# A change to a kernel

A Trainium2 kernel in raw Bass. Each change is traced through the code before it is run; then its result is given, and at the end why.

## The inputs

From the reference program:

~~~python
kernel_name = 'mk_gnn_resnorm_d4_gnn_r8_a44f54'
~~~

The reference program's inputs, by name, type and shape:

~~~text
x: float32 [6250, 128]
src: int32 [206250]
dst: int32 [206250]
edge_attr_64: float32 [206250, 64]
L0_gnn_W1: float32 [320, 128]
L0_gnn_b1: float32 [128]
L0_gnn_W2: float32 [128, 128]
L0_gnn_b2: float32 [128]
L0_gnn_U1: float32 [256, 128]
L0_gnn_c1: float32 [128]
L0_gnn_U2: float32 [128, 128]
L0_gnn_c2: float32 [128]
L0_gnn_gamma: float32 [128]
L0_gnn_beta: float32 [128]
L1_gnn_W: float32 [128, 128]
L1_gnn_att_src: float32 [4, 32]
L1_gnn_att_dst: float32 [4, 32]
L1_gnn_gat_bias: float32 [128]
L1_gnn_skip_W: float32 [128, 128]
L1_gnn_skip_b: float32 [128]
L1_gnn_ln_g: float32 [128]
L1_gnn_ln_b: float32 [128]
L2_gnn_W_src: float32 [128, 128]
L2_gnn_b_src: float32 [128]
L2_gnn_W_dst: float32 [128, 128]
L2_gnn_b_dst: float32 [128]
L2_gnn_W_val: float32 [128, 128]
L2_gnn_b_val: float32 [128]
L2_gnn_attn_l: float32 [4, 32]
L2_gnn_attn_r: float32 [4, 32]
L3_gnn_W: float32 [128, 128]
L3_gnn_att_src: float32 [8, 16]
L3_gnn_att_dst: float32 [8, 16]
L3_gnn_bias: float32 [128]
L3_gnn_gamma: float32 [128]
L3_gnn_beta: float32 [128]
~~~

## The kernel

This version passes the check below. Parts that the changes do not touch are left out, as marked.

~~~python
import concourse.bass as bass
from concourse import mybir
from contextlib import ExitStack
def gnn_program(nc, A, out):
    fp32 = mybir.dt.float32
    i32 = mybir.dt.int32
    ALU = mybir.AluOpType
    ACT = mybir.ActivationFunctionType
    AX = mybir.AxisListType
    P = 128
    N = out.shape[0]
    ED = A["edge_attr_64"].shape[0]
    K = A["src"].shape[2]
    CH = A["src"].shape[0]
    TILES = K * CH
    PAIRS = CH // 2
    GR = -(-K // 2)
    NP = A["x_cols"].shape[1]
    Q = 4
    BLK = Q * P
    NS = NP // BLK
    H, F = 8, 16
    FW = F + 1
    MW = H * FW
    SW = MW + H
    RW = SW + H
    JH = H * K
    S1 = K + 1
    NB = N // 64 + 1
    NBLK = -(-N // P)
    QN = [min(Q, NBLK - Q * s) for s in range(NS)]
    BATCH = [(0, 4), (4, 8), (8, 12), (12, K)]
    HALF = 8
    BIG = float(2 ** 100)
    SLOPE = 0.2
    EPS_LN = 1e-5
    PIECES = 4
    PIECE = TILES // PIECES
    JOIN = 2 * H * S1 + 2 * JH
    ctx = ExitStack()
    with ctx:
        def sb(name, shape, dt=fp32):
            return ctx.enter_context(nc.sbuf_tensor(name, shape, dt))
        counters = []
        def sem(name, counter=False):
            s = ctx.enter_context(nc.semaphore(name))
            if counter:
                counters.append(s)
            return s
        def chunk_sem(name):
            return sem(name, counter=True)
        def dram(name, shape, dt=fp32):
            return nc.dram_tensor(name, shape, dt, kind="Internal").ap()
# ... lines 54 to 60 left out
        G = sb("G", [P, 2, K, SW])
# ... lines 62 to 67 left out
        EF = HALF * P
        shared = sb("shared", [P, NB * P + 2 * EF])
        btab = shared[:, 0:NB * P].rearrange("p (j f) -> p j f", j=NB)
        ef = shared[:, NB * P:NB * P + 2 * EF].rearrange("p (b n) -> p b n", b=2)
        taken = [0]
        def part(n):
            o = taken[0]
            taken[0] += n
            return shared[:, o:o + n]
# ... lines 77 to 96 left out
        s_hid = part(2 * BLK).rearrange("p (r n) -> p r n", r=2)
        assert taken[0] <= NB * P + 2 * EF
        taken[0] = some_at
        NH = NBLK * H
# ... lines 101 to 103 left out
        own_rows = part(3 * Q * MW).rearrange("p (r q n) -> p r q n", r=3, q=Q)
        assert taken[0] <= NB * P + 2 * EF
        scratch = msg[:, :, :, :].rearrange("p b k n -> p (b k n)")
        gflat = G[:, :, :, :].rearrange("p b k n -> p (b k n)")
        mflat = memb[:, :, :].rearrange("p b n -> p (b n)")
        tflat = membT[:, :, :].rearrange("p k n -> p (k n)")
        def ring(flat, at, count, width=BLK):
            return flat[:, at:at + count * width].rearrange("p (r n) -> p r n", r=count)
        s_r, s_y, s_t = (ring(gflat, 2 * k * BLK, 2) for k in range(3))
        tab = ring(scratch, 0, 2, Q * RW).rearrange("p r (q n) -> p r q n", q=Q)
        s_new = ring(scratch, 2 * Q * RW, 3)
        s_x, s_base = ring(mflat, 0, 3), ring(mflat, 3 * BLK, 2)
        s_xb = ring(tflat, 0, 3)
        assert 2 * Q * RW + 3 * BLK <= 2 * K * SW and 5 * BLK <= 2 * K * P and 3 * BLK <= K * P
        def rowsof(a):
            return a.rearrange("p (q f) -> p q f", f=P)
        stats = sb("stats", [P, Q, 6])
        mv = sb("mv", [P, 2, 2, Q, 2])
        varn = sb("varn", [P, 2, 2, Q])
        rstd = sb("rstd", [P, 2, 2, Q])
        shift = sb("shift", [P, 2, 2, Q])
        minus_half = sb("minus_half", [P, Q])
        bnst = sb("bnst", [P, NS, 6])
        bnmv = sb("bnmv", [P, 2])
        bnsc = sb("bnsc", [P, 3])
        ident = sb("ident", [P, P])
        ones = sb("ones", [P, P])
        iota = sb("iota", [P, P])
        head8 = sb("head8", [P, H])
        head4 = sb("head4", [P, H])
        w1e = sb("w1e", [P, P])
        w2u = sb("w2u", [P, P])
        u1 = sb("u1", [P, 2, P])
        u2 = sb("u2", [P, P])
        wsk = sb("wsk", [P, P])
        wext = sb("wext", [P, 3, RW])
        atts = sb("atts", [P, 6, H])
        reps = sb("reps", [P, 6, P])
        biasrep = sb("biasrep", [P, 3, RW])
        b2_u1 = sb("b2_u1", [1, P])
        COL = {n: k for k, n in enumerate(
            ["L0_gnn_c1", "L0_gnn_b2", "L3_gnn_bias", "L3_gnn_gamma", "L3_gnn_beta", "L1_gnn_att_src",
             "L1_gnn_att_dst", "L2_gnn_attn_l", "L2_gnn_attn_r", "L3_gnn_att_src", "L3_gnn_att_dst",
             "L2_gnn_b_src", "L2_gnn_b_dst"])}
        REP = ["L0_gnn_gamma", "L1_gnn_ln_g", "L0_gnn_c2", "L1_gnn_gat_bias", "L0_gnn_beta", "L1_gnn_ln_b"]
        cols = sb("cols", [P, len(COL)])
        def col(name):
            return cols[:, COL[name]:COL[name] + 1]
        acc_flat = acc[:, :, :].rearrange("p w n -> p (w n)")
        TE = K * P + 1
        t_int = acc_flat[0:CH, 0:TE].bitcast(i32)
        t_flt = acc_flat[0:CH, TE:2 * TE]
        t_marks = acc_flat[0:CH, 2 * TE:2 * TE + 3 * K * P].rearrange("p (m n) -> p m n", m=3)
        TO = 2 * TE + 3 * K * P
        t_dst = acc_flat[:, TO:TO + TILES].bitcast(i32)
        TJ = TO + TILES
        t_join = acc_flat[0:CH, TJ:TJ + JOIN]
        t_small = acc_flat[0:CH, TJ + JOIN:TJ + JOIN + 8 * S1].rearrange("p (m k) -> p m k", m=8)
        TW = TJ + JOIN + 8 * S1
        t_skip = acc_flat[:, TW:TW + P]
        SO = 4 * BLK
# ... lines 165 to 171 left out
        ps = ctx.enter_context(nc.psum_tensor("ps", [P, 8, BLK], fp32))
# ... lines 173 to 189 left out
        gather_paced = sem("gather_paced")
        built = sem("constants_built")
        cleared = sem("weights_cleared")
        spread_in = sem("spread_weights_loaded")
# ... lines 194 to 227 left out
        fac_out, fac_spread, fac_used = (chunk_sem(f"factor_{w}") for w in ("turned", "spread", "applied"))
        max_first, max_ready, softened = chunk_sem("maxima_with_carry"), chunk_sem("maxima_ready"), chunk_sem("scores_softened")
        diff_ready, wgt_ready, wgt_turned = chunk_sem("differences_ready"), chunk_sem("weights_ready"), chunk_sem("weights_turned")
        maxf_ready, maxf_turned, maxf_kept = (chunk_sem(f"first_maxima_{w}") for w in ("ready", "turned", "kept"))
        row_clear = sem("run_slots_cleared")
        x_in = [sem(f"n_rows_loaded{r}") for r in range(3)]
        own_in = [sem(f"n_own_rows_loaded{r}") for r in range(3)]
        xnew_stored = [sem(f"n_new_rows_stored{r}") for r in range(3)]
        stored = [sem(f"n_table_rows_stored{r}") for r in range(2)]
        n_counts, n_some_out, n_some_in, n_some_row = (sem(f"n0_{w}") for w in (
            "counts", "flags_turned", "flags_kept", "flags_in_a_row"))
        n_agg, n_aggT_out, n_aggT_in, n_hid_out, n_hid_in = (sem(f"n0_{w}") for w in (
            "means", "means_turned", "means_kept", "hidden_out", "hidden"))
        n_dm, n_w, n_sel = (sem(f"n1_{w}") for w in ("differences", "weights", "shares"))
        n_upd, n_base, n_xb, n_read = (sem(f"n_{w}") for w in ("update_out", "base_ready", "residual_ready", "rows_read"))
        n_var, n_rstd, n_shift = ([sem(f"n_{w}{k}") for k in range(2)] for w in ("variance", "deviation", "shift"))
        n_y, n_xnew, n_newT, n_kept = (sem(f"n_{w}") for w in ("inner_ready", "new_rows", "turned", "turned_kept"))
        n_tab_out, n_tab_in, n_adt = (sem(f"n_{w}") for w in ("table_out", "table_ready", "target_scores_kept"))
        nvec, pvec = sem("node_vector_step"), sem("node_pool_step")
        b_feat, b_in = sem("b_feature"), sem("b_kept")
        bn_var, bn_rstd, bn_ready = sem("batch_variance"), sem("batch_deviation"), sem("batch_statistics")
        f_relu, f_res = sem("f_relu"), sem("f_residual")
        block = ctx.enter_context(nc.Block())
        N_LOADS = 13 + len(COL) + len(REP)
        N_BUILT = 10
        XP = [0, 3, 6, 9, NS]
        STEP_TABLES, STEP_ATT = 11, 12
        INNER, OUTER = 2 * NS, 3 * NS
        SLOTS = range(-3, NS + 4)
        PART = 4
        def at(t, late):
            return t - late if 0 <= t - late < NS else None
        def cols_of(s):
            return slice(s * BLK, s * BLK + QN[s] * P)
        def even(s, a, b):
            return acc[:, 8 * s + 1:8 * s + 2 * QN[s]:2, a:b]
        def odd_low(s, a, b):
            return acc[0:64, 8 * s:8 * s + 2 * QN[s] - 1:2, a:b]
        def odd_high(s, a, b):
            return acc[64:P, 8 * s + 2:8 * s + 2 * QN[s] + 1:2, a:b]
        PARTS = [(0, PART * Q), (PART * Q, NBLK)]
        def shares(m, s):
            return sel[:, m, s * Q * H:(s * Q + QN[s]) * H].rearrange("p (q h) -> p q h", h=H)
        def ring_uses(g, count):
            return g // count
        def past(l, c):
            return 2 + CH * l + c
        def gpast(l, c):
            return 2 + CH * (l - 1) + c
        @block.sync
        def _(sp):
            n_in = [0]
            def load(dst, src, s=loaded):
                sp.dma_start(dst, src).then_inc(s, 16)
                n_in[0] += s is loaded
            for k in range(4):
                d = slice(XP[k] * BLK, XP[k + 1] * BLK)
                load(xT[:, d], A["x_cols"][:, d], x_loaded[k])
                if k == 0:
                    for h in range(2):
                        load(w1[:, h, :], A["L0_gnn_W1"][h * P:(h + 1) * P, :], first_loaded)
                    load(b1rep, A["L0_gnn_b1"].rearrange("(o n) -> o n", o=1).to_broadcast([P, P]), first_loaded)
                    load(t_dst, A["dst_cols"], first_loaded)
            load(t_int, A["dst_rows"])
            for counter in counters:
                sp.sem_inc(counter, 1)
            def load_indices(l, c, b):
                sp.dma_start(idx[:, b, :], A["src"][bass.ds(c, 1), :, :]
                             .rearrange("o p k -> p (o k)")).then_inc(idx_loaded[b], 16)
            def load_edge_features(c, b):
                t0 = c * (K * P)
                sp.dma_start(ef[0:ED, b, :], A["edge_attr_64"][:, bass.ds(t0, EF)]).then_inc(ef_loaded[b], 16)
                sp.dma_start(ef[ED:2 * ED, b, 0:K * P - EF],
                             A["edge_attr_64"][:, bass.ds(t0 + EF, K * P - EF)]).then_inc(ef_loaded[b], 16)
            for b in range(2):
                load_indices(0, b, b)
                load_edge_features(b, b)
            for h in range(2):
                load(w1e[h * ED:(h + 1) * ED, :], A["L0_gnn_W1"][2 * P:2 * P + ED, :])
            load(w2t, A["L0_gnn_W2T"])
            for h in range(2):
                load(u1[:, h, :], A["L0_gnn_U1"][h * P:(h + 1) * P, :])
            load(u2[:, :], A["L0_gnn_U2"])
            load(wsk[:, :], A["L1_gnn_skip_W"])
            for k, name in enumerate(("L1_gnn_WT", "L2_gnn_W_srcT", "L2_gnn_W_dstT", "L3_gnn_WT")):
                load(wT[:, k, :], A[name])
            for name, k in COL.items():
                load(cols[:, k:k + 1], A[name].rearrange("(p o) -> p o", o=1))
            for k, name in enumerate(REP):
                load(reps[:, k, :], A[name].rearrange("(o n) -> o n", o=1).to_broadcast([P, P]))
            load(t_skip, A["L1_gnn_skip_b"].rearrange("(o n) -> o n", o=1).to_broadcast([P, P]))
            assert n_in[0] == N_LOADS, n_in
            sp.wait_ge(cleared, 1)
            for k, name in enumerate(("L1_gnn_W", "L2_gnn_W_val", "L3_gnn_W")):
                load(wext[:, k, 0:MW].rearrange("p (h f) -> p h f", h=H)[:, :, 0:F],
                     A[name].rearrange("p (h f) -> p h f", h=H), spread_in)
            load(t_bias[:, 1, 0:MW].rearrange("p (h f) -> p h f", h=H)[:, :, 0:F],
                 A["L2_gnn_b_val"].rearrange("(o h f) -> o h f", o=1, h=H), spread_in)
            def store_first(s):
                sp.wait_ge(row0_ready, s + 1)
                sp.dma_start(rows[0][s * BLK:(s + 1) * BLK, :].rearrange("(q p) c -> p q c", p=P),
                             rowsof(scratch[:, (s % 4) * BLK:(s % 4 + 1) * BLK])).then_inc(row0_stored[s % 4], 16)
            for s in range(NS):
                store_first(s)
            sp.wait_ge(step, STEP_TABLES)
            for m in range(3):
                sp.dma_start(marks_all.rearrange("(c k) (m n) -> m c k n", k=K, m=3)[m],
                             t_marks[:, m, :].rearrange("c (k n) -> c k n", k=K)).then_inc(tables_in, 16)
            sp.dma_start(joins_all, t_join).then_inc(tables_in, 16)
            def load_marks(l, c, b):
                sp.dma_start(marks[0:JH, b, :], marks_all[bass.ds(c * K, K), :].unsqueeze(0)
                             .to_broadcast([H, K, 3 * P])).then_inc(marks_loaded[b], 16)
                sp.dma_start(join[0:1, b, :], joins_all[bass.ds(c, 1), :]).then_inc(marks_loaded[b], 16)
            def edges(l, c, b, h, last=False):
                if last:
                    return
                sp.wait_ge(gathered[l][b], 16 * K * (h + 1))
                load_indices(l, c + 2, b)
                if l == 0:
                    sp.wait_ge(pre_ready[3], past(0, c))
                    load_edge_features(c + 2, b)
                else:
                    sp.wait_ge(max_ready, gpast(l, c))
                    sp.wait_ge(maxf_ready, gpast(l, c))
# ... lines 352 to 368 left out
            def store_features(l, s):
                g = NS * l + s
                n, r = QN[s], g % 3
                sp.wait_ge(n_xnew, g + 1)
                sp.dma_start(xrows[l + 1][s * BLK:s * BLK + n * P, :].rearrange("(q p) c -> p q c", p=P),
                             rowsof(s_new[:, r, 0:n * P])).then_inc(xnew_stored[r], 16)
            def store_table(l, s):
                g = NS * l + s
                n, r = QN[s], g % 2
                sp.wait_ge(n_tab_in, g + 1)
                sp.dma_start(rows[l + 1][s * BLK:s * BLK + n * P, :].rearrange("(q p) c -> p q c", p=P),
                             tab[:, r, 0:n, 0:SW]).then_inc(stored[r], 16)
# ... lines 381 to 431 left out
        def _(pool):
            nc.gpsimd.memset(ones[:, :], 1.0).then_inc(built, 1)
            nc.gpsimd.iota(iota[:, :], [[1, P]], base=0, channel_multiplier=0,
                           allow_small_or_imprecise_dtypes=True).then_inc(built, 1)
            nc.gpsimd.memset(wext[:, :, :], 0.0)
            nc.gpsimd.memset(t_bias, 0.0).then_inc(built, 1)
            pool.wait_ge(built, 3)
            nc.gpsimd.memset(t_bias[:, :, 0:MW].rearrange("p l (h f) -> p l h f", h=H)[:, :, :, F], 1.0).then_inc(built, 1)
            pool.wait_ge(built, 4)
            pool.sem_inc(cleared, 1)
            nc.gpsimd.affine_select(out=ident[:, :], in_=ones[:, :], compare_op=ALU.is_equal, fill=0.0, base=0,
                                    pattern=[[-1, P]], channel_multiplier=1).then_inc(built, 1)
            nc.gpsimd.affine_select(out=head8[:, :], in_=ones[:, 0:H], compare_op=ALU.is_ge, fill=0.0,
                                    base=0, pattern=[[-F, H]], channel_multiplier=1).then_inc(built, 1)
            pool.wait_ge(built, 6)
            nc.gpsimd.affine_select(out=head8[:, :], in_=head8[:, :], compare_op=ALU.is_ge, fill=0.0,
                                    base=F - 1, pattern=[[F, H]], channel_multiplier=-1).then_inc(built, 1)
            nc.gpsimd.affine_select(out=head4[:, :].rearrange("p (a b) -> p a b", b=2), in_=ones[:, 0:H]
                                    .rearrange("p (a b) -> p a b", b=2), compare_op=ALU.is_ge, fill=0.0,
                                    base=0, pattern=[[-2 * F, H // 2], [0, 2]], channel_multiplier=1).then_inc(built, 1)
            pool.wait_ge(built, 8)
            nc.gpsimd.affine_select(out=head4[:, :].rearrange("p (a b) -> p a b", b=2), in_=head4[:, :]
                                    .rearrange("p (a b) -> p a b", b=2), compare_op=ALU.is_ge, fill=0.0,
                                    base=2 * F - 1, pattern=[[2 * F, H // 2], [0, 2]],
                                    channel_multiplier=-1).then_inc(built, 1)
            nc.gpsimd.memset(minus_half[:, :], -0.5).then_inc(built, 1)
            def edges(l, c, b, h, early=False):
                pool.wait_ge(idx_loaded[b], 16 * (PAIRS * l + h + 1))
                if not early:
                    pool.wait_ge(messages, past(l, c - 2))
                pool.sem_inc(gather_paced, 1)
                for t in range(K):
                    nc.gpsimd.indirect_dma_start(
                        G[:, b, t, 0:rows[l].shape[1]], None, rows[l],
                        bass.IndirectOffsetOnAxis(idx[:, b, t:t + 1], 0)).then_inc(gathered[l][b], 16)
            paced = [0]
            def then(ins):
                paced[0] += 1
                ins.then_inc(pvec, 1)
                pool.wait_ge(pvec, paced[0])
            def addends(l, s):
# ... lines 473 to 476 left out
                def rep(k):
                    return reps[:, k, :].unsqueeze(1).to_broadcast([P, n, P])
# ... lines 479 to 483 left out
                else:
                    pool.wait_ge(own_in[x], 16 * (len([k for k in range(NS, g) if k % 3 == x]) + 1))
                    pool.wait_ge(n_sel, 1 if s < PART else 2)
                    then(nc.gpsimd.tensor_tensor(
                        s_base[:, g % 2, 0:n * P].rearrange("p (q h f) -> p q h f", q=n, h=H),
# ... lines 489 to 494 left out
            def power(k, l, s):
                g = NS * l + s
                pool.wait_ge(n_var[k], g + 1)
                if s >= 2:
                    pool.wait_ge((n_y, n_xnew)[k], g - 1)
                n = QN[s]
                nc.gpsimd.tensor_tensor(rstd[:, k, g % 2, 0:n], varn[:, k, g % 2, 0:n], minus_half[:, 0:n],
                                        ALU.pow).then_inc(n_rstd[k], 1)
            def node_stage(l):
                for t in SLOTS:
                    if l < 2:
                        s = at(t, 0)
                        if s is not None:
                            power(0, l, s)
                        s = at(t, -1)
                        if s is not None:
                            addends(l, s)
                    s = at(t, 0)
                    if s is not None:
                        power(1, l, s)
# ... lines 515 to 540 left out
        def _(pe):
# ... lines 542 to 552 left out
            for j in range(NBLK + 1):
                k = j // 4
                if j % 4 == 0 and k >= 2:
                    pe.wait_ge(btab_ready, k - 1)
                last = mm(ps[:, 6 + k % 2, (j % 4) * P:(j % 4 + 1) * P], xT[:, P * j:P * (j + 1)], w1[:, 1, :],
                          start=True, stop=True)
                if j % 4 == 3 or j == NBLK:
                    last.then_inc(btab_out, 1)
            def late_setup():
                pe.wait_ge(loaded, 16 * N_LOADS)
                pe.wait_ge(spread_in, 64)
                pe.wait_ge(step, STEP_ATT)
                for k, w in enumerate((0, 0, 1, 2, 3, 3)):
                    mm(ps[:, 7, k * H:(k + 1) * H], wT[:, w, :], atts[:, k, :], start=True, stop=True)
                mm(ps[0:1, 7, 48:56], col("L2_gnn_b_src"), atts[:, 2, :], start=True, stop=True)
                mm(ps[0:1, 7, 56:64], col("L2_gnn_b_dst"), atts[:, 3, :], start=True, stop=True)
                mm(ps[0:1, 7, 64:192], col("L0_gnn_b2"), u1[:, 1, :], start=True, stop=True)
                mm(ps[:, 7, 192:320], w2t, u1[:, 1, :], start=True, stop=True).then_inc(setup_pe, 1)
                pe.wait_ge(setup_copied, 1)
                mm(ps[:, 7, 0:3 * RW], ones[0:1, :], t_bias.rearrange("p l n -> p (l n)"),
                   start=True, stop=True).then_inc(setup_pe, 1)
                pe.wait_ge(setup_copied, 2)
            def turn(l, c, b, batches):
                if 0 in batches:
                    pe.wait_ge(memb_ready, past(l, c))
                for j in batches:
                    if j < 2:
                        pe.wait_ge(turned_kept[j + 2], past(l, c - 1))
                    else:
                        pe.wait_ge(turned_kept[j - 2], past(l, c))
                    for k in range(*BATCH[j]):
# ... lines 584 to 586 left out
                    last.then_inc(turned[j], 1)
            def sums(l, c, b, width, parts):
                if c is not None:
                    pe.wait_ge(added[GR - 1], past(l, c - 1))
                for k in range(K):
                    if l == 0 and k in (0, 4, 8, 12):
                        pe.wait_ge(hidden[k // 4], past(0, c))
                    last = mm(ps_sum[k // 2][:, 0:width], memb[:, b, k * P:(k + 1) * P],
                              msg[:, b, k, 0:width], start=k % 2 == 0, stop=k % 2 == 1 or k == K - 1)
                last.then_inc(summed, 1)
            def window_numbers(c):
                return nc.values_load_multi_w_load_instructions(
                    jtab[0:1, bass.ds(c * GR, GR)], engines=(pe.engine,), min_val=0, max_val=NB - 1,
                    skip_runtime_bounds_check_because="targets are node numbers")[1]
            def pre(c, b, j, win):
                pe.wait_ge(turned_kept[j], past(0, c))
                if j < 2:
                    pe.wait_ge(pre_added[j + 2], past(0, c - 1))
                else:
                    pe.wait_ge(pre_added[j - 2], past(0, c))
                for k in range(*BATCH[j]):
                    o = ps_pre[j % 2][:, (k - BATCH[j][0]) * P:(k - BATCH[j][0] + 1) * P]
                    mm(o, membT[:, k, :], btab[:, bass.ds(win[k // 2], 1), :].rearrange("p o f -> p (o f)"),
                       start=True, stop=False)
                    low = k < HALF
                    e = ef[0:ED, b, k * P:(k + 1) * P] if low else ef[ED:2 * ED, b, (k - HALF) * P:(k - HALF + 1) * P]
                    w = w1e[0:ED, :] if low else w1e[ED:2 * ED, :]
                    last = mm(o, e, w, start=False, stop=True)
                last.then_inc(pre_ready[j], 1)
            def mlp(c, b, h, ahead=True):
                win = window_numbers(c)
                pe.wait_ge(ef_loaded[b], 32 * (h + 1))
                pre(c, b, 0, win)
                pre(c, b, 1, win)
                if ahead:
                    turn(0, c + 1, 1 - b, (0, 1))
                pre(c, b, 2, win)
                if ahead:
                    turn(0, c + 1, 1 - b, (2,))
                pre(c, b, 3, win)
                if ahead:
                    turn(0, c + 1, 1 - b, (3,))
                sums(0, c, b, P + 1, None)
            def target_scores(l, c, b, k0, k1):
                if k0 == 0:
                    pe.wait_ge(adz_ready, gpast(l, c))
                for j in range(4):
                    if k0 <= BATCH[j][0] < k1:
                        pe.wait_ge(turned_kept[j], past(l, c))
                for k in range(k0, k1):
                    last = mm(ps_sc[b][0:JH, :], adz[:, k // 2, K - 1 - k:K - 1 - k + JH], membT[:, k, :],
                              start=k == 0, stop=False)
                if k1 == K:
                    last.then_inc(dst_done, 1)
            def attention(l, c, b, ahead=True):
                pe.wait_ge(sc_kept, gpast(l, c))
                mm(ps_sc[b][0:JH, :], sflat[:, :], ident[:, :], start=False, stop=True).then_inc(sc_ready, 1)
                if ahead:
                    turn(l, c + 1, 1 - b, (0, 1))
                pe.wait_ge(seg_all, gpast(l, c))
                for w, e, s in ((0, P - 1, 1), (1, 0, 0)):
                    last = mm(ps_run[:, w * H * S1:(w + 1) * H * S1].rearrange("p (h k) -> p h k", h=H)[:, :, s:s + K],
                              segm[0:JH, e:e + 1], ident[0:JH, 0:JH].rearrange("p (h k) -> p h k", h=H),
                              start=True, stop=True)
# ... lines 651 to 655 left out
                for w in range(2):
                    last = mm(ps_col[0:JH, w:w + 1], carry[0:1, w * JH:(w + 1) * JH], ones[0:1, 0:1],
                              start=True, stop=True)
                last.then_inc(carry_out, 1)
# ... lines 660 to 669 left out
                pe.wait_ge(fac_less, gpast(l, c))
                mm(ps_fac, memb[0:1, b, 0:P], factor[0:1, 2 * H:4 * H], start=True, stop=True).then_inc(fac_out, 1)
                pe.wait_ge(messages, past(l, c))
                if l == 1:
                    pe.wait_ge(maxf_kept, gpast(l, c))
                sums(l, c, b, SW if l == 1 else MW, None)
            def edges(l, c, b, h, ahead=True):
                if l == 0:
                    mlp(c, b, h, ahead)
                else:
                    attention(l, c, b, ahead)
            def turn_means(s):
                pe.wait_ge(n_agg, s + 1)
                if s:
                    pe.wait_ge(n_aggT_in, s)
                for q in range(QN[s]):
                    last = nc.tensor.transpose(n_aggT[:, q * P:(q + 1) * P], acc[:, 2 * (Q * s + q) + 1, 0:P], ident[:, :])
                last.then_inc(n_aggT_out, 1)
            def hidden_products(s):
                d = cols_of(s)
                n = QN[s] * P
                if s:
                    pe.wait_ge(n_hid_in, s)
                mm(n_hidden[:, 0:n], u1[:, 0, :], xT[:, d], start=True, stop=False)
                if s == 0:
                    pe.wait_ge(n_some_row, 32)
                mm(n_hidden[:, 0:n], b2_u1[0:1, :], some_row[0:1, d], start=False, stop=False)
                pe.wait_ge(n_aggT_in, s + 1)
                mm(n_hidden[:, 0:n], w2u[:, :], s_agg[:, s % 2, 0:n], start=False, stop=True).then_inc(n_hid_out, 1)
            def update(l, s):
                g = NS * l + s
# ... lines 701 to 712 left out
            def turn_rows(l, s):
                g = NS * l + s
                pe.wait_ge(n_xnew, g + 1)
                if s:
                    pe.wait_ge(n_kept, g)
                for q in range(QN[s]):
                    f = slice(q * P, (q + 1) * P)
                    last = nc.tensor.transpose(n_turned[:, f], s_new[:, g % 3, f], ident[:, :])
                last.then_inc(n_newT, 1)
            def table_products(l, s):
                g = NS * l + s
                pe.wait_ge(n_kept, g + 1)
                if s:
                    pe.wait_ge(n_tab_in, g)
                for q in range(QN[s]):
                    n = s * BLK + q * P
                    last = mm(n_tab[q // 2][:, (q % 2) * RW:(q % 2 + 1) * RW], xT[:, n:n + P], wext[:, l, :],
                              start=True, stop=True)
                last.then_inc(n_tab_out, 1)
# ... lines 732 to 784 left out
        def _(act):
            def copy(dst, src):
                return nc.scalar.activation(dst, src, ACT.Copy)
# ... lines 788 to 796 left out
            def keep_turned(l, c, j):
                act.wait_ge(turned[j], past(l, c))
                if l == 0:
                    act.wait_ge(pre_ready[j], past(l, c - 1))
                k0, k1 = BATCH[j]
                copy(membT[:, k0:k1, :], ps_mT[j % 2][:, 0:(k1 - k0) * P].rearrange("p (k n) -> p k n", k=k1 - k0)
                     ).then_inc(turned_kept[j], 1)
            def window_numbers(c):
                return nc.values_load_multi_w_load_instructions(
                    jtab[0:1, bass.ds(c * GR, GR)], engines=(act.engine,), min_val=0, max_val=NB - 1,
                    skip_runtime_bounds_check_because="targets are node numbers")[1]
            def pad_scores(l, c):
                win = window_numbers(c)
                act.wait_ge(dst_done, gpast(l, c - 1))
                for g in range(GR):
                    last = copy(adz[:, g, K - 1:K - 1 + JH].rearrange("p (h k) -> p h k", k=K)[:, :, 0],
                                adt[:, bass.ds(win[g] + 1, 1), :].rearrange("p o h -> p (o h)"))
                last.then_inc(adz_ready, 1)
            def relu(c, b, j):
                act.wait_ge(pre_added[j], past(0, c))
                m = msg[:, b, BATCH[j][0]:BATCH[j][1], 0:P]
                nc.scalar.activation(m, m, ACT.Relu).then_inc(hidden[j], 1)
            def mlp(c, b, ahead=True):
                for j in range(4):
                    relu(c, b, j)
                    if ahead and j == 1:
                        keep_turned(0, c + 1, 0)
                        keep_turned(0, c + 1, 1)
                    if ahead and j > 1:
                        keep_turned(0, c + 1, j)
# ... lines 827 to 849 left out
            def edges(l, c, b, h, ahead=True):
                if l == 0:
                    mlp(c, b, ahead)
                else:
                    attention(l, c, b, h, ahead)
            def normalise(dst, src, k, r, n, signal):
                for q in range(n):
                    f = slice(q * P, (q + 1) * P)
                    last = nc.scalar.activation(dst[:, f], src[:, f], ACT.Identity, bias=shift[:, k, r, q:q + 1],
                                                scale=rstd[:, k, r, q:q + 1])
                last.then_inc(signal, 1)
            def keep_means(s):
                act.wait_ge(n_aggT_out, s + 1)
                if s >= 2:
                    act.wait_ge(n_hid_out, s - 1)
                n = QN[s] * P
                copy(s_agg[:, s % 2, 0:n], n_aggT[:, 0:n]).then_inc(n_aggT_in, 1)
            def keep_hidden(s):
                act.wait_ge(n_hid_out, s + 1)
                if s >= 2:
                    act.wait_ge(n_upd, s - 1)
                n = QN[s] * P
                nc.scalar.activation(s_hid[:, s % 2, 0:n], n_hidden[:, 0:n], ACT.Relu,
                                     bias=col("L0_gnn_c1")).then_inc(n_hid_in, 1)
            def inner(l, s):
                g = NS * l + s
                act.wait_ge(n_shift[0], g + 1)
                if s >= 2:
                    act.wait_ge(n_var[1], g - 1)
                normalise(s_y[:, g % 2, :], s_r[:, g % 2, :], 0, g % 2, QN[s], n_y)
            def outer(l, s):
                g = NS * l + s
                act.wait_ge(n_shift[1], g + 1)
                if s >= 3:
                    act.wait_ge(n_newT, g - 2)
                if g >= 3 and l < 2:
                    act.wait_ge(xnew_stored[g % 3], 16 * ring_uses(g, 3))
                normalise(s_new[:, g % 3, :], s_t[:, g % 2, :], 1, g % 2, QN[s], n_xnew)
            def keep_rows(l, s):
                g = NS * l + s
                act.wait_ge(n_newT, g + 1)
                copy(xT[:, cols_of(s)], n_turned[:, 0:QN[s] * P]).then_inc(n_kept, 1)
            def keep_scores(l, s):
                g = NS * l + s
                n = QN[s]
                act.wait_ge(n_tab_in, g + 1)
                ad = tab[:, g % 2, 0:n, SW:RW]
                if l == 0:
                    copy(own_src[:, s * Q:s * Q + n, :], tab[:, g % 2, 0:n, MW:SW])
                copy(adt[:, 8 * s + 1:8 * s + 2 * n:2, :], ad)
                copy(adt[0:64, 8 * s:8 * s + 2 * n - 1:2, :], ad[0:64])
                copy(adt[64:P, 8 * s + 2:8 * s + 2 * n + 1:2, :], ad[64:P]).then_inc(n_adt, 1)
            def own_weights(part):
                j0, j1 = PARTS[part]
                act.wait_ge(n_dm, part + 1)
                e = sel[:, :, j0 * H:j1 * H]
                nc.scalar.activation(e, e, ACT.Exp).then_inc(n_w, 1)
# ... lines 907 to 933 left out
            for l in range(4):
# ... lines 935 to 944 left out
                with act.Fori(0, PAIRS - 1) as i:
                    edges(l, 2 * i + 1, 1, i)
                    edges(l, 2 * i + 2, 0, i + 1)
                edges(l, CH - 1, 1, PAIRS - 1, ahead=False)
            for s in range(NS):
                act.wait_ge(n_newT, OUTER + s + 1)
# ... lines 951 to 954 left out
            def batch_normalise(s):
                if s >= 2:
                    act.wait_ge(f_res, s - 1)
                n = QN[s] * P
                nc.scalar.activation(s_y[:, s % 2, 0:n], acc_flat[:, s * BLK:s * BLK + n], ACT.Relu, bias=bnsc[:, 1:2],
                                     scale=bnsc[:, 0:1]).then_inc(f_relu, 1)
            def last_rows(s):
                g = INNER + s
                act.wait_ge(n_shift[0], g + 1)
                if s >= 3:
                    act.wait_ge(xnew_stored[g % 3], 16 * ring_uses(g, 3))
                normalise(s_new[:, g % 3, :], ps[:, s % 2, :], 0, s % 2, QN[s], n_xnew)
            for t in SLOTS:
                s = at(t, -2)
                if s is not None:
                    batch_normalise(s)
                s = at(t, 1)
                if s is not None:
                    last_rows(s)
        @block.vector
        def _(dve):
            tt, ts, stt = nc.vector.tensor_tensor, nc.vector.tensor_scalar, nc.vector.scalar_tensor_tensor
            scan = nc.vector.tensor_tensor_scan
            done = [0]
            def link(ins):
                done[0] += 1
                ins.then_inc(step, 1)
                dve.wait_ge(step, done[0])
            dve.wait_ge(first_loaded, 16 * 4)
            link(ts(jtab[0:1, :].rearrange("p (c g) -> p c g", c=CH),
                    t_dst[0:1, :].rearrange("p (c k) -> p c k", c=CH)[:, :, 0:K:2], 6, None, ALU.arith_shift_right))
            link(ts(t_dst, t_dst, P - 1, None, ALU.bitwise_and))
            link(nc.vector.tensor_copy(rel[:, :], t_dst))
            def first_rows(s):
                dve.wait_ge(row0_out, s + 1)
                if s >= 4:
                    dve.wait_ge(row0_stored[s % 4], 16 * (s // 4))
                tt(rowsof(scratch[:, (s % 4) * BLK:(s % 4 + 1) * BLK]), rowsof(ps[:, s % 2, :]),
                   b1rep.unsqueeze(1).to_broadcast([P, Q, P]), ALU.add).then_inc(row0_ready, 1)
            for s in range(NS):
                first_rows(s)
            def make_membership(l, c, b):
                r = rel[:, bass.ds(c * K, K)].unsqueeze(2).to_broadcast([P, K, P])
                w = ps_iota.unsqueeze(1).to_broadcast([P, K, P])
                dve.wait_ge(summed, past(l, c - 2))
                tt(memb[:, b, :].rearrange("p (k n) -> p k n", k=K), r, w,
                   ALU.is_equal).then_inc(memb_ready, 1)
            def late_setup():
                dve.wait_ge(built, N_BUILT)
                for k, (m, name) in enumerate(((head4, "L1_gnn_att_src"), (head4, "L1_gnn_att_dst"), (head4, "L2_gnn_attn_l"),
                                               (head4, "L2_gnn_attn_r"), (head8, "L3_gnn_att_src"), (head8, "L3_gnn_att_dst"))):
                    o = ts(atts[:, k, :], m[:, :], col(name), None, ALU.mult)
                link(tt(reps[:, 3, :], reps[:, 3, :], t_skip, ALU.add))
            def tables():
                link(nc.vector.tensor_copy(t_flt, t_int))
                by_tile = t_flt[:, 1:TE].rearrange("p (k n) -> p k n", k=K)
                m3 = t_marks[:, :, :]
# ... lines 1012 to 1014 left out
                tt(m3[:, 2, :].rearrange("p (k n) -> p k n", k=K), by_tile, by_tile[:, :, P - 1:P].to_broadcast([CH, K, P]),
                   ALU.not_equal)
                link(nc.vector.memset(m3[:, 0, 0:1], 1.0))
                link(ts(m3, m3, -BIG, None, ALU.mult))
                first, last = by_tile[:, :, 0], by_tile[:, :, P - 1]
                before = t_flt[:, 0:1]
                cont, single, both, back = (t_small[:, m, 0:K] for m in (2, 3, 4, 5))
                nxt = t_small[:, 6, 0:K]
                tt(cont[:, 0:1], first[:, 0:1], before, ALU.is_equal)
                nc.vector.memset(nxt, 0.0)
                tt(single, first, last, ALU.is_equal)
                link(tt(cont[:, 1:K], first[:, 1:K], last[:, 0:K - 1], ALU.is_equal))
                link(nc.vector.tensor_copy(nxt[:, 0:K - 1], cont[:, 1:K]))
                tt(both, single, cont, ALU.mult)
                link(tt(back, single, nxt, ALU.mult))
                link(nc.vector.memset(t_join, -BIG))
                fwd = t_join[:, 0:H * S1].rearrange("p (h k) -> p h k", h=H)
                bwd = t_join[:, H * S1:2 * H * S1].rearrange("p (h k) -> p h k", h=H)
                c_in = t_join[:, 2 * H * S1:2 * H * S1 + JH].rearrange("p (h k) -> p h k", h=H)
                c_back = t_join[:, 2 * H * S1 + JH:JOIN].rearrange("p (h k) -> p h k", h=H)
                for k, (dst, src) in enumerate(((fwd[:, :, 1:S1], both), (bwd[:, :, 0:K], back), (c_in, cont), (c_back, nxt))):
                    o = ts(dst, src.unsqueeze(1).to_broadcast([CH, H, K]), 1.0, BIG, ALU.subtract, ALU.mult)
                link(o)
                assert done[0] == STEP_TABLES, done
            def extend_weights():
                dve.wait_ge(setup_pe, 1)
                nc.vector.tensor_copy(wext[:, :, MW:RW], ps[:, 7, 0:6 * H].rearrange("p (l n) -> p l n", l=3))
                nc.vector.tensor_copy(t_bias[:, 1, MW:RW], ps[0:1, 7, 48:64])
                nc.vector.tensor_copy(b2_u1[0:1, :], ps[0:1, 7, 64:192])
                nc.vector.tensor_copy(w2u[:, :], ps[:, 7, 192:320]).then_inc(setup_copied, 1)
                dve.wait_ge(setup_pe, 2)
                nc.vector.tensor_copy(biasrep[:, :, :].rearrange("p l n -> p (l n)"), ps[:, 7, 0:3 * RW]).then_inc(setup_copied, 1)
            def window_numbers(c):
                return nc.values_load_multi_w_load_instructions(
                    jtab[0:1, bass.ds(c * GR, GR)], engines=(dve.engine,), min_val=0, max_val=NB - 1,
                    skip_runtime_bounds_check_because="targets are node numbers")[1]
            def keep_factor(l, c):
                dve.wait_ge(fac_out, gpast(l, c))
                ts(fspread[:, :], ps_fac, 1.0, None, ALU.add).then_inc(fac_spread, 1)
            def rescale(l, c, win):
                dve.wait_ge(fac_spread, gpast(l, c))
                two = acc[:, bass.ds(win[0], 2), :]
                dve.wait_ge(added[GR - 1], past(l, c - 1))
                if l == 1:
                    tt(two[:, :, MW:SW], two[:, :, MW:SW], fspread[:, H:2 * H].unsqueeze(1).to_broadcast([P, 2, H]), ALU.mult)
                a = two[:, :, 0:MW].rearrange("p w (h c) -> p w h c", h=H)
                tt(a, a, fspread[:, 0:H].unsqueeze(1).unsqueeze(3).to_broadcast([P, 2, H, FW]), ALU.mult).then_inc(fac_used, 1)
            def add_sums(l, c, win, g0, g1):
                width = (P + 1, SW, MW, MW)[l]
                for g in range(g0, g1):
                    if g == 0 and l:
                        dve.wait_ge(fac_used, gpast(l, c))
                    else:
                        dve.wait_ge(added[g - 1], past(l, c) if g else past(l, c - 1))
                    a = acc[:, bass.ds(win[g] + 1, 1), 0:width].rearrange("p o n -> p (o n)")
                    tt(a, a, ps_sum[g][:, 0:width], ALU.add).then_inc(added[g], 1)
            def mlp(c, b, h, prev=True, ahead=True):
                if ahead:
                    make_membership(0, c + 1, 1 - b)
                if prev:
                    win = window_numbers(c - 1)
                    dve.wait_ge(summed, past(0, c - 1))
                    add_sums(0, c - 1, win, 0, GR)
                dve.wait_ge(gathered[0][b], 16 * K * (h + 1))
                for j in range(4):
                    k0, k1 = BATCH[j]
                    dve.wait_ge(pre_ready[j], past(0, c))
                    o = tt(msg[:, b, k0:k1, 0:P], G[:, b, k0:k1, 0:P],
                           ps_pre[j % 2][:, 0:(k1 - k0) * P].rearrange("p (k f) -> p k f", k=k1 - k0),
                           ALU.add)
                    o.then_inc(pre_added[j], 1)
                dve.wait_ge(pre_added[3], past(0, c))
                dve.sem_inc(messages, 1)
            def hk(a):
                return a.rearrange("p (h k) -> p h k", h=H)
            def attention(l, c, b, h, prev=True, ahead=True):
# ... lines 1091 to 1107 left out
                HS = H * S1
# ... lines 1109 to 1115 left out
                dve.wait_ge(run_back, gpast(l, c))
                nc.vector.tensor_copy(hk(ps_run[:, 0:HS])[:, :, 0], hk(fwd)[:, :, K]).then_inc(run_kept, 1)
                both = runs[0:1, 0:2 * (HS + 1)].rearrange("p (w n) -> p w n", w=2)[:, :, 0:HS]
                both = both.rearrange("p w (h k) -> p w h k", h=H)[:, :, :, 0:K]
# ... lines 1120 to 1124 left out
                c0 = hk(carry[0:1, 0:JH])[:, :, 0]
                nc.vector.tensor_copy(factor[0:1, 0:H], c0).then_inc(fac_max, 1)
                tt(factor[0:1, H:2 * H], c0, hk(bwd)[:, :, 0], ALU.max).then_inc(fac_raw, 1)
                dve.wait_ge(fac_max, gpast(l, c))
# ... lines 1129 to 1160 left out
            def edges(l, c, b, h, prev=True, ahead=True):
                if l == 0:
                    mlp(c, b, h, prev, ahead)
                else:
                    attention(l, c, b, h, prev, ahead)
            def finish_edges(l):
                win = window_numbers(CH - 1)
                dve.wait_ge(summed, past(l, CH - 1))
                if l:
                    keep_factor(l, CH - 1)
                    rescale(l, CH - 1, win)
                add_sums(l, CH - 1, win, 0, GR)
                dve.wait_ge(added[GR - 1], past(l, CH - 1))
            count = [0]
            def then(ins):
                count[0] += 1
                ins.then_inc(nvec, 1)
                dve.wait_ge(nvec, count[0])
            def moments(src, k, r, n, signal):
                for q in range(n):
                    o = nc.vector.bn_stats(stats[:, q, :], src[:, q * P:(q + 1) * P])
                then(o)
                for q in range(n):
                    o = nc.vector.bn_aggr(mv[:, k, r, q, :], stats[:, q, :])
                then(o)
                ts(varn[:, k, r, 0:n], mv[:, k, r, 0:n, 1], EPS_LN, None, ALU.add).then_inc(signal, 1)
            def shifts(k, r, n, ready, value, signal):
                dve.wait_ge(ready, value)
                stt(shift[:, k, r, 0:n], mv[:, k, r, 0:n, 0], -1.0, rstd[:, k, r, 0:n], ALU.mult,
                    ALU.mult).then_inc(signal, 1)
            def of_heads(a, n=F):
                return a.rearrange("p q (h f) -> p q h f", h=H)[:, :, :, 0:n]
            def all_sums(dst, a, j0, j1, step=1):
                def cols_at(p0, p1, i):
                    v = acc[p0:p1, 2 * j0 + i:2 * j1 + i - 1:2, :]
                    return v[:, :, a] if step == 1 else v[:, :, 0:MW].rearrange("p j (h f) -> p j h f", h=H)[:, :, :, a]
                tt(dst[0:64], cols_at(0, 64, 1), cols_at(0, 64, 0), ALU.add)
                then(tt(dst[64:P], cols_at(64, P, 1), cols_at(64, P, 2), ALU.add))
            def both_halves(s, a, b):
                e = even(s, a, b)
                tt(e[0:64], e[0:64], odd_low(s, a, b), ALU.add)
                then(tt(e[64:P], e[64:P], odd_high(s, a, b), ALU.add))
                return e
            def by_head(a):
                return a.rearrange("p (j h) -> p j h", h=H)
            def counts_of_all():
                nc.vector.memset(adt[0:64, 2 * NBLK:2 * NBLK + 1, :], 0.0)
                number, inverse, some = (counts[:, m, :] for m in range(3))
                all_sums(number, P, 0, NBLK)
                then(ts(inverse, number, 1.0, None, ALU.max))
                then(nc.vector.reciprocal(inverse, inverse))
                tt(some, number, inverse, ALU.mult).then_inc(n_counts, 1)
# ... lines 1213 to 1226 left out
            def own_shares(part):
                j0, j1 = PARTS[part]
                d = slice(j0 * H, j1 * H)
                n = (j1 - j0) * H
                z = zsum[:, d]
                dve.wait_ge(n_w, part + 1)
                then(tt(z, z, sel[:, 1, d], ALU.mult))
                then(stt(z, z, 1e-16, sel[:, 0, d], ALU.add, ALU.add))
                then(nc.vector.reciprocal(z, z))
                o = tt(sel[:, :, d], sel[:, :, d], zsum[:, d].unsqueeze(1).to_broadcast([P, 2, n]), ALU.mult)
                o.then_inc(n_sel, 1)
                dve.wait_ge(n_sel, part + 1)
            def inverse_weights(add, least):
                all_sums(by_head(zsum), F, 0, NBLK, FW)
                if add:
                    then(ts(zsum, zsum, add, least, ALU.add, ALU.max))
                else:
                    then(ts(zsum, zsum, least, None, ALU.max))
                then(nc.vector.reciprocal(zsum, zsum))
            def weighed(e, w, dst=None):
                n = w.shape[1]
                f = of_heads(e)
                return tt(f if dst is None else dst, f, w.unsqueeze(3).to_broadcast([P, n, H, F]), ALU.mult)
            def wide(a, n):
                return a.rearrange("p (q h f) -> p q h f", q=n, h=H)
            def weights_of(s):
                return zsum[:, s * Q * H:(s * Q + QN[s]) * H].rearrange("p (q h) -> p q h", h=H)
            def means(s):
                e = both_halves(s, 0, P)
                inv = counts[:, 1, s * Q:s * Q + QN[s]].unsqueeze(2).to_broadcast([P, QN[s], P])
                tt(e, e, inv, ALU.mult).then_inc(n_agg, 1)
            def shared_sums(s):
                then(weighed(both_halves(s, 0, MW), shares(1, s)))
            def update(l, s):
                g = NS * l + s
                n, r = QN[s], g % 2
                if s >= 2:
                    dve.wait_ge(n_y, g - 1)
                dve.wait_ge(n_base, g + 1)
                dve.wait_ge(n_upd, g + 1)
                d = s_r[:, r, 0:n * P]
                then(tt(d, n_update[:, 0:n * P], s_base[:, r, 0:n * P], ALU.add))
                if l:
                    then(tt(wide(d, n), wide(d, n), of_heads(even(s, 0, MW)), ALU.add))
                moments(d, 0, r, n, n_var[0])
# ... lines 1272 to 1288 left out
            def value_sums(s):
                g = NS * 2 + s
                if s >= 2:
                    dve.wait_ge(n_xnew, g - 1)
                then(weighed(both_halves(s, 0, MW), weights_of(s), wide(s_t[:, g % 2, 0:QN[s] * P], QN[s])))
            def table(l, s):
                g = NS * l + s
                n, r = QN[s], g % 2
                if g >= 2:
                    dve.wait_ge(stored[r], 16 * ring_uses(g, 2))
                    dve.wait_ge(n_adt, g - 1)
                dve.wait_ge(n_tab_out, g + 1)
                for h in range(-(-n // 2)):
                    m = min(2, n - 2 * h)
                    o = tt(tab[:, r, 2 * h:2 * h + m, :], n_tab[h][:, 0:m * RW].rearrange("p (q n) -> p q n", q=m),
                           biasrep[:, l, :].unsqueeze(1).to_broadcast([P, m, RW]), ALU.add)
                o.then_inc(n_tab_in, 1)
# ... lines 1306 to 1342 left out
            for l in range(4):
                if l:
                    node_stage(l - 1)
                    nc.vector.memset(adz[:, :, :], 0.0).then_inc(adz_clear, 1)
                    nc.vector.memset(factor[0:1, 3 * H:4 * H], -1.0).then_inc(row_clear, 1)
                    nc.vector.memset(ps_run, -BIG).then_inc(row_clear, 1)
                    dve.wait_ge(row_clear, 2 * l)
                if l == 0:
# ... lines 1351 to 1358 left out
                    link(nc.vector.memset(msg[:, :, :, P:P + 1], 1.0))
                    dve.wait_ge(built, N_BUILT)
                    dve.wait_ge(btab_ready, NBLK // 4 + 1)
                else:
                    dve.wait_ge(n_adt, NS * l)
                nc.vector.tensor_copy(ps_iota, iota[:, :]).then_inc(iota_kept, 1)
                dve.wait_ge(iota_kept, l + 1)
                make_membership(l, 0, 0)
                nc.vector.memset(acc[:, :, :], 0.0).then_inc(acc_clear, 1)
                dve.wait_ge(acc_clear, l + 1)
                edges(l, 0, 0, 0, prev=False)
# ... lines 1370 to 1409 left out
def _lay(a, pad, value):
    import numpy as np
    return np.pad(a, [(0, pad)] + [(0, 0)] * (a.ndim - 1), constant_values=value)
def kernel(**inputs):
# ... lines 1414 to 1416 left out
    P, K = 128, 13
# ... lines 1418 to 1439 left out
    before = np.concatenate([np.full((1, 1), -1, rows.dtype), rows[:-1, -1:]])
# ... lines 1441 to 1444 left out
    for name, v in arrays.items():
        aps[name] = nc.dram_tensor(f"in_{name}", v.shape, mybir.dt.from_np(v.dtype), kind="ExternalInput").ap()
        fed[f"in_{name}"] = v
    out = nc.dram_tensor("out", (n, P), mybir.dt.float32, kind="ExternalOutput").ap()
# ... lines 1449 to 1452 left out
~~~

## The check

Each version is built for the chip and then run in the instruction-level simulator with its race detector on. The run must end, and the outputs must be finite and agree with the reference within bounds. A version can fail by a data race, a semaphore race, a deadlock, NaN or inf, wrong values, a read of memory that it has not written, or a refusal by the build. The simulator fills memory that was never written with NaN and refuses most reads of bytes that still belong to an earlier tile.

## Change 1, to the kernel above

~~~diff
--- before.py
+++ after.py
@@ -131,7 +131,7 @@
         iota = sb("iota", [P, P])
         head8 = sb("head8", [P, H])
         head4 = sb("head4", [P, H])
-        w1e = sb("w1e", [P, P])
+        w1e = sb("w1e", [P, 2, P])
         w2u = sb("w2u", [P, P])
         u1 = sb("u1", [P, 2, P])
         u2 = sb("u2", [P, P])
@@ -249,7 +249,7 @@
         f_relu, f_res = sem("f_relu"), sem("f_residual")
         block = ctx.enter_context(nc.Block())
         N_LOADS = 13 + len(COL) + len(REP)
-        N_BUILT = 10
+        N_BUILT = 13
         XP = [0, 3, 6, 9, NS]
         STEP_TABLES, STEP_ATT = 11, 12
         INNER, OUTER = 2 * NS, 3 * NS
@@ -303,7 +303,7 @@
                 load_indices(0, b, b)
                 load_edge_features(b, b)
             for h in range(2):
-                load(w1e[h * ED:(h + 1) * ED, :], A["L0_gnn_W1"][2 * P:2 * P + ED, :])
+                load(w1e[h * ED:(h + 1) * ED, h, :], A["L0_gnn_W1"][2 * P:2 * P + ED, :])
             load(w2t, A["L0_gnn_W2T"])
             for h in range(2):
                 load(u1[:, h, :], A["L0_gnn_U1"][h * P:(h + 1) * P, :])
@@ -608,10 +608,8 @@
                     o = ps_pre[j % 2][:, (k - BATCH[j][0]) * P:(k - BATCH[j][0] + 1) * P]
                     mm(o, membT[:, k, :], btab[:, bass.ds(win[k // 2], 1), :].rearrange("p o f -> p (o f)"),
                        start=True, stop=False)
-                    low = k < HALF
-                    e = ef[0:ED, b, k * P:(k + 1) * P] if low else ef[ED:2 * ED, b, (k - HALF) * P:(k - HALF + 1) * P]
-                    w = w1e[0:ED, :] if low else w1e[ED:2 * ED, :]
-                    last = mm(o, e, w, start=False, stop=True)
+                    h = k // HALF
+                    last = mm(o, ef[:, b, (k - h * HALF) * P:(k - h * HALF + 1) * P], w1e[:, h, :], start=False, stop=True)
                 last.then_inc(pre_ready[j], 1)
             def mlp(c, b, h, ahead=True):
                 win = window_numbers(c)
@@ -980,6 +978,9 @@
                 done[0] += 1
                 ins.then_inc(step, 1)
                 dve.wait_ge(step, done[0])
+            for h in range(2):
+                nc.vector.memset(w1e[(1 - h) * ED:(2 - h) * ED, h, :], 0.0).then_inc(built, 1)
+            nc.vector.memset(ef[ED:2 * ED, :, K * P - EF:EF], 0.0).then_inc(built, 1)
             dve.wait_ge(first_loaded, 16 * 4)
             link(ts(jtab[0:1, :].rearrange("p (c g) -> p c g", c=CH),
                     t_dst[0:1, :].rearrange("p (c k) -> p c k", c=CH)[:, :, 0:K:2], 6, None, ALU.arith_shift_right))
~~~

### Trace

1. The hunks, in order.
   - `w1e` grows from `[P, P]` to `[P, 2, P]`, which is 512 more bytes per partition.
   - `N_BUILT` goes from 10 to 13.
   - The two loads of `w1e` go to `w1e[h*ED:(h+1)*ED, h, :]`.
   - In `pre`, the edge matmul takes all partitions of `ef` and of `w1e[:, h, :]`, with `h = k // HALF`, into the same `ps_pre` bank.
   - At the head of the vector stream, three memsets are added: two on `w1e`, one on `ef[ED:2*ED, :, K*P-EF:EF]`. Each carries `.then_inc(built, 1)`.

2. Shapes. With `P` = 128, `K` = 13 and `HALF` = 8, `EF` is 1024 and `K*P` is 1664. `ED` is the row count of `edge_attr_64`, and `w1e` was filled as two halves of `ED` rows, so `ED` is taken as 64. For k = 0, h is 0 and the columns are 0:128. For k = 7 they are 896:1024. For k = 8, h is 1 and the columns are 0:128. For k = 12 they are 512:640. All lie inside 1024. Both operands now span 128 partitions starting at 0, and the output is one 128-column slice, so the operands are legal.

3. Does the wider contraction add wrong terms? For k < 8 the upper 64 rows of `ef` meet `w1e[64:128, 0, :]`. The memset with h = 0 covers `w1e[64:128, 0, :]`. For k >= 8 the lower rows meet `w1e[0:64, 1, :]`, which the memset with h = 1 covers. Zero times finite data is zero, so the sums are unchanged.

4. Can an unwritten byte of `ef` enter? The upper load fills columns 0:640 of partitions 64:128. Columns 640:1024 are read there for k = 5, 6, 7, and without a write the matmul would read memory that was never written. The third memset covers 640:1024 in both slots `b`, and the later `load_edge_features` never touches that range. For the printed writers, those bytes stay zero. Closed, for layer 0.

5. Does a load collide with a memset? The loads write `w1e[0:64, 0]` and `w1e[64:128, 1]`, while the memsets write the other two quarters. The `ef` load and the `ef` memset meet at column 640 without overlap. Disjoint.

6. Are the memsets ordered before the matmuls? The vector engine's `late_setup` does `dve.wait_ge(built, N_BUILT)`, now 13, and then a `link`, which brings `step` to `STEP_ATT` = 12. The tensor engine's `late_setup` waits `pe.wait_ge(step, STEP_ATT)`. At 13 every increment of both engines has arrived, provided the total is 13. The printed pool increments are ones, iota, `t_bias` zero, `t_bias` ones, ident, head8, head4... Counted singly: 1 ones, 2 iota, 3 `t_bias` zeros, 4 `t_bias` ones, 5 ident, 6 head8 first, 7 head8 second, 8 head4 first, 9 head4 second, 10 `minus_half`. With three from the vector engine the total is 13. The final wait is sound and can be reached.

7. The intermediate waits on `built` remain. The pool stream has `pool.wait_ge(built, 3)`, then 4, then 6, then 8, all with their old values. Before the change only pool instructions raised `built`, so a value of 3 meant that the pool's own first three counted instructions had finished. Can another increment now meet these waits?

8. Order of the new increments. The three memsets come before `dve.wait_ge(first_loaded, 16 * 4)` and have no wait of their own. They are the first datapath work printed in the vector block. The pool block begins with `nc.gpsimd.memset(ones[:, :], 1.0)`, also with no wait. Nothing printed orders one stream against the other. The architecture page of the Trainium skill states that the engines run in parallel, each with its own instruction stream, and meet only through semaphores.

9. Run by hand, one early schedule. The vector engine finishes two memsets of 128 columns and one of 2 × 384 columns, so `built` is 3 with no pool instruction complete. `pool.wait_ge(built, 3)` then passes. The next instruction writes 1.0 at column F of each head in `t_bias`, although the earlier `nc.gpsimd.memset(t_bias, 0.0)` may not be complete. At `built` = 4, one pool increment suffices, and `pool.sem_inc(cleared, 1)` fires.

10. Consequence at `cleared`. The sync engine does `sp.wait_ge(cleared, 1)` and then loads into `wext` and `t_bias`. With `ones` alone complete, the zeroing of `wext` may still be running, and a DMA and a pool memset then write the same bytes with nothing between them. The same slack affects `pool.wait_ge(built, 6)`: the in-place `affine_select` on `head8` could start with only three pool increments done. The same holds at 8 for `head4`.

11. A late schedule. If the vector memsets finish after the pool's third increment, the wait at 3 is met by pool increments. So the same wait value is met by different sets of increments depending on timing. Does a later line exclude that? The `dve.wait_ge(built, N_BUILT)` lines come after, and no pool line waits on the vector engine before its setup. Not closed: the ambiguity exists in the program on every schedule, even where the data comes out right.

12. Remaining places. `w1e` grows by 512 bytes per partition; the full space total cannot be formed from the printed lines, and the growth is small. Whether a setup buffer shares the columns of `ef` cleared by the memset rests on left-out `part` lines. No deadlock follows, since the vector memsets need nothing and 13 is reached.

13. Weighing. The arithmetic and the zero padding hold. The certain fault is that `built`, formerly raised by one engine, now receives unordered increments from two, while the pool's waits at 3, 4, 6 and 8 still read it as the pool's own progress. The semaphore ambiguity comes first, at `pool.wait_ge(built, 3)`; the data races on `t_bias`, `wext` and `head8` are what follows from it on some schedules. The forecast is a semaphore race, with a data race as the nearest alternative.

Verdict before the run: it fails with a semaphore race (chance of passing: 5 in 100).

### Result

The version failed with a semaphore race.

~~~text
SemaphoreRace: Pool (I-793) waits for semaphore $111 constants_built >= 3, which can be met by Pool (I-788) (incremented it to 1), DVE (I-6648) (incremented it to 2), DVE (I-6649) (incremented it to 3) and also by Pool (I-788) (incremented it to 1), Pool (I-789) (incremented it to 4), Pool (I-791) (incremented it to 6): on hardware the wait may pass after either.
~~~

## Trying a fix

Steps 9 and 11 found it. Of the message's first set, DVE I-6648 and I-6649 bring `constants_built` to 2 and 3 after Pool I-788; in its second set Pool I-789 and I-791 reach 4 and 6. The repair must leave `built` to Pool alone and return `N_BUILT` to 10.

~~~diff
--- before.py
+++ after.py
@@ -250,5 +250,5 @@
         block = ctx.enter_context(nc.Block())
         N_LOADS = 13 + len(COL) + len(REP)
-        N_BUILT = 13
+        N_BUILT = 10
         XP = [0, 3, 6, 9, NS]
         STEP_TABLES, STEP_ATT = 11, 12
@@ -980,6 +980,6 @@
                 dve.wait_ge(step, done[0])
             for h in range(2):
-                nc.vector.memset(w1e[(1 - h) * ED:(2 - h) * ED, h, :], 0.0).then_inc(built, 1)
-            nc.vector.memset(ef[ED:2 * ED, :, K * P - EF:EF], 0.0).then_inc(built, 1)
+                nc.vector.memset(w1e[(1 - h) * ED:(2 - h) * ED, h, :], 0.0)
+            nc.vector.memset(ef[ED:2 * ED, :, K * P - EF:EF], 0.0)
             dve.wait_ge(first_loaded, 16 * 4)
             link(ts(jtab[0:1, :].rearrange("p (c g) -> p c g", c=CH),
~~~

Only Pool raises `built`, so its waits at 3, 4, 6 and 8 regain one meaning, and 10 is reached. The memsets need no count: they precede every `link` on the vector engine, and `pe.wait_ge(step, STEP_ATT)` covers them as it covers the uncounted `atts` writes. No semaphore or space is added. The remaining risk is a left-out buffer sharing the cleared `ef` columns, or a left-out call order of `late_setup`. Chance of passing: 85 in 100.

The patched version passed the check.

The run confirms that the patch cures the fault: no race was reported, with the wider operands and the zeroing kept; it was not run on a chip. It gives up only the memsets' own count: their order now rests on the later `link` increments of the same engine. The order of the `late_setup` calls and the sharing of the `ef` columns rested on left-out lines, as the forecast said. No other printed place needs mending.

## Why change 1 failed

The message refuses a wait which different sets of increments can meet. An increment that the wait did not count races only when it is ordered neither after the wait nor after the increments that the wait counted; the three from the vector engine are ordered after neither. Before the change the pool block alone raised `built` in the printed lines, so its waits at 3, 4, 6 and 8 counted its own finished instructions.

The data on a chip could come out wrong. The architecture page of the Trainium skill says that engines run in parallel and meet only through semaphores, so `cleared` could release the loads into `wext` and `t_bias` while their zeroing is unfinished. Actual damage depends on timing and was not run.

The trace in hindsight. The forecast was right. Steps 7 to 9 decided it, with the wait at 3 failing first. The recount of step 6 holds: ten pool increments plus three are 13. The data races of steps 9, 10 and 13 were reported by no run; the load into `wext` is the strongest. They rest on the same waits, whose meaning the patched version restores. Step 2 inferred `ED` = 64 from the two halves of `w1e`, since no printed line gives the value, and step 12 left the buffer overlay to unseen lines; the patched version keeps the operands and memsets, which supports steps 2 to 5 in the simulator.

To carry over. When an increment from another engine is added to a semaphore, check every intermediate wait on it, beyond the final total: an increment ordered neither after the wait nor after the increments that it counts can stand in for one that the wait was meant to count.
